# Zeroing row 0 of the DRAM table v_tab at start-up, and the wait for it before the first-row gathers

A Trainium2 kernel in raw Bass, reviewed for correctness before it was run.

## The reference

~~~python
import numpy as np
import jax
import jax.numpy as jnp
def _softmax(x, axis=-1):
    return jax.nn.softmax(x, axis=axis)
def _gelu(x):
    return jax.nn.gelu(x, approximate=True)
def _silu(x):
    return jax.nn.silu(x)
def _sigmoid(x):
    return jax.nn.sigmoid(x)
def _layernorm(x, axis=-1, eps=1e-05):
    m = jnp.mean(x, axis=axis, keepdims=True)
    v = jnp.var(x, axis=axis, keepdims=True)
    return (x - m) / jnp.sqrt(v + eps)
def _scatter_add(tgt, idx, src, axis=0):
    return tgt.at[idx].add(src)
def _segment_sum(src, seg, n):
    return jax.ops.segment_sum(src, seg, n)
kernel_name = 'mk_gnn_preln_d2_gnn_r64_fec763'
def setup_inputs(seed: int=0):
    np.random.seed(seed)
    _w = jnp.asarray
    def _rec_inputs():
        import jax
        import jax.numpy as jnp
        _gk = jax.random.key(seed)
        x = -0.000202 + 1 * jax.random.normal(jax.random.fold_in(_gk, 1), (100000, 128), jnp.float32)
        src = jax.random.randint(jax.random.fold_in(_gk, 2), (50000,), 0, 100000, jnp.int32)
        dst = jax.random.randint(jax.random.fold_in(_gk, 3), (50000,), 0, 100000, jnp.int32)
        _o = jnp.argsort(dst, stable=True)
        src = src[_o]
        dst = dst[_o]
        edge_attr_16 = 0.000254156 + 0.999948 * jax.random.normal(jax.random.fold_in(_gk, 12), (50000, 16), jnp.float32)
        edge_weight = 0.00176116 + 0.999358 * jax.random.normal(jax.random.fold_in(_gk, 14), (50000,), jnp.float32)
        return (x, src, dst, edge_attr_16, edge_weight)
    x, src, dst, edge_attr_16, edge_weight = _rec_inputs()
    def _L0_gnn_setup():
        import jax, jax.numpy as jnp
        import numpy as np
        N, E, D_IN, D_H, D_E, L = (50000, 12500, 128, 128, 16, 3)
        LN_EPS = 1e-05
        key = jax.random.key(seed)
        ks = jax.random.split(key, 8)
        x = jax.random.normal(ks[0], (N, D_IN), jnp.float32)
        edge_index = jax.random.randint(ks[1], (2, E), 0, N, jnp.int32)
        edge_attr = jax.random.normal(ks[2], (E, D_E), jnp.float32)
        s = lambda d: 1.0 / np.sqrt(d)
        lin_w = jax.random.normal(ks[3], (L, D_IN, D_H), jnp.float32) * s(D_IN)
        edge_w1 = jax.random.normal(ks[4], (L, D_E, D_H), jnp.float32) * s(D_E)
        edge_b1 = jnp.zeros((L, D_H), jnp.float32)
        edge_w2 = jax.random.normal(ks[5], (L, D_H, D_H), jnp.float32) * s(D_H)
        edge_b2 = jnp.zeros((L, D_H), jnp.float32)
        bias = jnp.zeros((L, D_H), jnp.float32)
        ln_w = jnp.ones((L, D_H), jnp.float32)
        ln_b = jnp.zeros((L, D_H), jnp.float32)
        return dict(x=x, edge_attr=edge_attr, lin_w=lin_w, edge_w1=edge_w1, edge_b1=edge_b1, edge_w2=edge_w2, edge_b2=edge_b2, bias=bias, ln_w=ln_w, ln_b=ln_b, edge_index=edge_index)
    _L0_gnn_all = _L0_gnn_setup()
    _L0_gnn_in = {k: v for k, v in _L0_gnn_all.items() if k in ('lin_w', 'edge_w1', 'edge_b1', 'edge_w2', 'edge_b2', 'bias', 'ln_w', 'ln_b')}
    del _L0_gnn_all
    def _L1_gnn_setup():
        import jax, jax.numpy as jnp
        import numpy as np
        N_NODES = 50000
        N_PAIRS = 625000
        F = 128
        key = jax.random.key(seed)
        k1, k2, k3, k4, k5 = jax.random.split(key, 5)
        x = jax.random.normal(k1, (N_NODES, F), dtype=jnp.float32)
        alpha_ij = jax.random.normal(k2, (N_PAIRS,), dtype=jnp.float32)
        idx_i = jax.random.randint(k3, (N_PAIRS,), 0, N_NODES, dtype=jnp.int32)
        idx_j = jax.random.randint(k4, (N_PAIRS,), 0, N_NODES, dtype=jnp.int32)
        W = jax.random.normal(k5, (F, F), dtype=jnp.float32) / np.sqrt(F)
        return {'x': x, 'alpha_ij': alpha_ij, 'idx_i': idx_i, 'idx_j': idx_j, 'W': W}
    _L1_gnn_all = _L1_gnn_setup()
    _L1_gnn_in = {k: v for k, v in _L1_gnn_all.items() if k in ('W',)}
    del _L1_gnn_all
    return {'x': x, 'src': src, 'dst': dst, 'edge_attr_16': edge_attr_16, 'edge_weight': edge_weight, 'L0_gnn_lin_w': _L0_gnn_in['lin_w'], 'L0_gnn_edge_w1': _L0_gnn_in['edge_w1'], 'L0_gnn_edge_b1': _L0_gnn_in['edge_b1'], 'L0_gnn_edge_w2': _L0_gnn_in['edge_w2'], 'L0_gnn_edge_b2': _L0_gnn_in['edge_b2'], 'L0_gnn_bias': _L0_gnn_in['bias'], 'L0_gnn_ln_w': _L0_gnn_in['ln_w'], 'L0_gnn_ln_b': _L0_gnn_in['ln_b'], 'L1_gnn_W': _L1_gnn_in['W']}
def reference(x, src, dst, edge_attr_16, edge_weight, L0_gnn_lin_w, L0_gnn_edge_w1, L0_gnn_edge_b1, L0_gnn_edge_w2, L0_gnn_edge_b2, L0_gnn_bias, L0_gnn_ln_w, L0_gnn_ln_b, L1_gnn_W):
    import jax
    import jax.numpy as jnp
    def _L0_gnn_ref(x, edge_attr, lin_w, edge_w1, edge_b1, edge_w2, edge_b2, bias, ln_w, ln_b, edge_index):
        import jax, jax.numpy as jnp
        import numpy as np
        N, E, D_IN, D_H, D_E, L = (50000, 12500, 128, 128, 16, 3)
        LN_EPS = 1e-05
        row, col = (edge_index[0], edge_index[1])
        n = x.shape[0]
        deg = jax.ops.segment_sum(jnp.ones(row.shape, x.dtype), col, num_segments=n)
        dis = jnp.where(deg > 0, jax.lax.rsqrt(jnp.maximum(deg, 1e-30)), 0.0)
        w = dis[row] * dis[col]
        h = x
        for l in range(L):
            hx = h @ lin_w[l]
            ea = jax.nn.relu(edge_attr @ edge_w1[l] + edge_b1[l]) @ edge_w2[l] + edge_b2[l]
            msg = hx[row] * w[:, None] + ea
            out = jax.ops.segment_sum(msg, col, num_segments=n) + bias[l]
            mu = out.mean(-1, keepdims=True)
            var = ((out - mu) ** 2).mean(-1, keepdims=True)
            h = jax.nn.relu((out - mu) * jax.lax.rsqrt(var + LN_EPS) * ln_w[l] + ln_b[l])
        return h
    def _L1_gnn_ref(x, alpha_ij, idx_i, idx_j, W):
        import jax, jax.numpy as jnp
        import numpy as np
        N_NODES = 50000
        N_PAIRS = 625000
        F = 128
        v = jnp.matmul(x, W)
        msg = alpha_ij[:, None] * v[idx_j]
        return jax.ops.segment_sum(msg, segment_ids=idx_i, num_segments=x.shape[0])
    edge_index = jnp.stack([src, dst])
    h = jnp.maximum(_layernorm(x, axis=-1), 0.0)
    x = x + _L0_gnn_ref(h, edge_attr_16, L0_gnn_lin_w, L0_gnn_edge_w1, L0_gnn_edge_b1, L0_gnn_edge_w2, L0_gnn_edge_b2, L0_gnn_bias, L0_gnn_ln_w, L0_gnn_ln_b, edge_index)
    h = jnp.maximum(_layernorm(x, axis=-1), 0.0)
    x = x + _L1_gnn_ref(h, edge_weight, src, dst, L1_gnn_W)
    return x
_drawn_inputs = setup_inputs
def setup_inputs(seed=0):
    import zlib
    import numpy as np
    out = dict(_drawn_inputs(seed))
    spreads = {'L0_gnn_edge_b1': (0.0, 0.1),
     'L0_gnn_edge_b2': (0.0, 0.1),
     'L0_gnn_bias': (0.0, 0.1),
     'L0_gnn_ln_w': (1.0, 0.2),
     'L0_gnn_ln_b': (0.0, 0.1)}
    factors = {}
    for name, (base, spread) in spreads.items():
        noise = np.random.default_rng([zlib.crc32(name.encode()), seed]).standard_normal(out[name].shape)
        drawn = base * np.exp(spread * noise) if base else spread * noise
        out[name] = jnp.asarray(drawn.astype(out[name].dtype))
    for name, factor in factors.items():
        out[name] = (out[name] * factor).astype(out[name].dtype)
    return out
~~~

## The kernel before

This version passed the check below.

Parts that the change does not touch are left out, as marked.

~~~python
import concourse.bass as bass
from concourse import mybir
from contextlib import ExitStack
N = 100000
E = 50000
D = 128
DE = 16
LAYERS = 3
P = 128
GT = 4
GROUPS = -(-E // (P * GT))
ITERS = GROUPS // 2
TILES = GROUPS * GT
EP = TILES * P
GE = GT * P
DUMP = N + 1
ROWS_OUT = DUMP + GE
SKIP = 2 * N
LN_EPS = 1e-5
FAR = 2.0 * EP
RP, CR = 780, 13
CHUNKS = RP // CR
REST = N - P * RP
CW = CR * D
TQ = TILES // GT
# ... lines 26 to 33 left out
def gnn(nc, t):
    f32, i32 = mybir.dt.float32, mybir.dt.int32
    ALU, ACT = mybir.AluOpType, mybir.ActivationFunctionType
    ctx = ExitStack()
    with ctx:
        def sb(name, shape, dt=f32):
            return ctx.enter_context(nc.sbuf_tensor(name, shape, dt))
        def ps(name):
            return ctx.enter_context(nc.psum_tensor(name, [P, GE], f32))
        def sem(name):
            return ctx.enter_context(nc.semaphore(name))
# ... lines 45 to 52 left out
        carry = sb("carry", [3, LAYERS * D])
        zeros = sb("zeros", [P, 2000])
        dst_b = sb("dst_b", [P, TILES], i32)
        dst_b_prev = sb("dst_b_prev", [P, TILES], i32)
# ... lines 57 to 92 left out
        first_v = sb("first_v", [TQ, GT * D])
        attr_s = sb("attr_s", [P, EP // 8])
        root_s = sb("root_s", [P, EP // 8])
        y, ho, x1, v_in, zz = (root_s[:, k * 2 * GE:(k + 1) * 2 * GE] for k in range(5))
        xin = sb("xin", [P, 2 * CW])
        xout = sb("xout", [P, 2 * CW])
        base = sb("base", [P, D])
        stage_idx = sb("stage_idx", [P, 2 * GT], i32)
        stage_idx2 = sb("stage_idx2", [P, 2 * GT], i32)
        stage_idx3 = sb("stage_idx3", [P, 2 * GT], i32)
        stage_row = sb("stage_row", [P, 2 * 2 * GT])
        stage_cols = sb("stage_cols", [P, 2 * 4 * GT])
        gat = sb("gat", [P, 2 * GE])
        rows = sb("rows", [P, 2 * GE], i32)
        rows_src = sb("rows_src", [P, 2 * GE], i32)
        attr = sb("attr", [DE + 1, 2 * GE])
        rank3 = sb("rank3", [3, 2 * GE])
        eq = sb("eq", [P, 2 * GE])
        same_src = attr_s
        rT = sb("rT", [P, GE])
        hT = sb("hT", [P, GE])
        z = sb("z", [P, GE])
        xd = sb("xd", [P, 2 * GE])
        stats = sb("stats", [P, GT * 6])
        mv = sb("mv", [P, 2 * GT * 2])
        sc = sb("sc", [P, 2 * GT * 2])
        eps = sb("eps", [P, 1])
        junk = root_s[:, 0:GT * GE]
        psT, psR, psZ = (ps(n) for n in ("psT", "psR", "psZ"))
        psS = psZ
        psU = [[ps("psU00"), ps("psU01")], [ps("psU10"), ps("psU11")]]
        def sums(q, b, rows=P):
            return psU[q][b % 2][0:rows, (b // 2) * P:(b // 2 + 1) * P]
        def dram(name, shape, dt=f32):
            return nc.dram_tensor(name, shape, dt, kind="Internal").ap()
        node_tab = dram("node_tab", (N, 2))
        attr_d = dram("attr_d", (DE + 1, EP))
        rank3_d = dram("rank3_d", (3, EP))
        dis_d = dram("dis_d", (EP,))
        head_d = dram("head_d", (EP,))
        h_tab = [dram(f"h_tab{l}", (EP + 1, D)) for l in range(2)]
        v_tab = dram("v_tab", (EP + 1, D))
        out = t["out"]
        credits_ = sem("credits_")
        loaded = sem("loaded")
        zeroed = sem("zeroed")
        dve_step = sem("dve_step")
        pool_step = sem("pool_step")
        seam_up = sem("seam_up")
        seam_flat = sem("seam_flat")
        seam_down = sem("seam_down")
        edge_ready = sem("edge_ready")
        edge_stored = sem("edge_stored")
        attr_loaded = sem("attr_loaded")
        attr_scaled = sem("attr_scaled")
        attr_stored = sem("attr_stored")
        turned_loaded = sem("turned_loaded")
        dis_turned = sem("dis_turned")
        tab_zeroed = [sem("tab_zeroed0"), sem("tab_zeroed1")]
        tab_free = [sem("tab_free0"), sem("tab_free1")]
        own_in = [sem("own_in0"), sem("own_in1")]
        own_kept = Count(sem("own_kept"))
        x_in = [sem("x_in0"), sem("x_in1")]
        x_based = Count(sem("x_based"))
        base_out = [sem("base_out0"), sem("base_out1")]
        dup_rows = [sem("dup_rows0"), sem("dup_rows1")]
        dup_done = Count(sem("dup_done"))
        idx_ready = sem("idx_ready")
        staged = sem("staged")
        gathered = [sem("gathered0"), sem("gathered1")]
        xd_in = [sem("xd_in0"), sem("xd_in1")]
        x1_out = [sem("x1_out0"), sem("x1_out1")]
        rows_in = [sem("rows_in0"), sem("rows_in1")]
        stored = [sem("stored0"), sem("stored1")]
        var_ready = sem("var_ready")
        root_ready = sem("root_ready")
        sum_var = Count(sem("sum_var"))
        sum_root = Count(sem("sum_root"))
        row_var = Count(sem("row_var"))
        row_root = Count(sem("row_root"))
        normed = Count(sem("normed"))
        g_ready = Count(sem("g_ready"))
        T_done = Count(sem("T_done"))
        hT_ready = Count(sem("hT_ready"))
        R_done = Count(sem("R_done"))
        rT_ready = Count(sem("rT_ready"))
        Z_done = Count(sem("Z_done"))
        z_ready = Count(sem("z_ready"))
        eq_ready = Count(sem("eq_ready"))
        U_done = Count(sem("U_done"), GT)
        carried = Count(sem("carried"), GT)
        stat_done = Count(sem("stat_done"), GT)
        U_free = Count(sem("U_free"))
        y_ready = Count(sem("y_ready"))
        act_done = Count(sem("act_done"))
        h_ready = Count(sem("h_ready"))
        x1_ready = Count(sem("x1_ready"))
        zz_ready = Count(sem("zz_ready"))
        T2_done = Count(sem("T2_done"))
        zT_ready = Count(sem("zT_ready"))
        V_done = Count(sem("V_done"))
        firsts_in = sem("firsts_in")
        firsts_out = sem("firsts_out")
        added = sem("added")
        v_loaded = [sem("v_loaded0"), sem("v_loaded1")]
        eqs_ready = Count(sem("eqs_ready"))
        M_done = Count(sem("M_done"))
        m_ready = Count(sem("m_ready"))
        C_done = Count(sem("C_done"))
        c_ready = Count(sem("c_ready"))
        def G(l, i, q):
            return i * 2 + (GROUPS * l + q)
        def cut(buf, q, b, w=P):
            return buf[:, (q * GT + b) * w:(q * GT + b + 1) * w]
        def part(buf, q, w=GE):
            return buf[:, q * w:(q + 1) * w]
        block = ctx.enter_context(nc.Block())
        @block.sync
        def _(sp):
            def load(dst, src):
                sp.dma_start(dst, src).then_inc(loaded, 16)
            load(dst_b[:, :], t["dst_b"])
            load(dst_b_prev[:, :], t["dst_b_prev"])
            load(dst_b_next[:, :], t["dst_b_next"])
            for k in range(3):
                load(pos_b[:, k * TILES:(k + 1) * TILES], t["pos_b"][k])
            load(ident[:, :], t["ident"])
            load(src_a[:, :], t["src_a"])
            load(dst_a[:, :], t["dst_a"])
            load(dst_a_prev[:, :], t["dst_a_prev"])
            load(dump_a[:, :], t["dump_a"])
            load(ew_a[:, :], t["ew_a"])
            load(before[:, :], t["before"])
            load(lin_w[:, :].rearrange("p (l d) -> p l d", l=LAYERS), t["lin_w"].rearrange("l p d -> p l d"))
            load(edge_w2[:, :].rearrange("p (l d) -> p l d", l=LAYERS), t["edge_w2"].rearrange("l p d -> p l d"))
            load(edge_w1[:, :].rearrange("p (l d) -> p l d", l=LAYERS), t["edge_w1"].rearrange("l p d -> p l d"))
            load(out_w[:, :], t["out_w"])
            load(ln_w[:, :], t["ln_w"].rearrange("(o l) d -> o (l d)", o=1).broadcast_to([P, LAYERS * D]))
            load(ln_b[:, :], t["ln_b"].rearrange("(o l) d -> o (l d)", o=1).broadcast_to([P, LAYERS * D]))
            load(last_bias[:, :], t["bias"][LAYERS - 1:LAYERS, :].broadcast_to([P, D]))
            load(carry[1:2, :], t["bias"].rearrange("(o l) d -> o (l d)", o=1))
            load(carry[2:3, :], t["edge_b2"].rearrange("(o l) d -> o (l d)", o=1))
            sp.dma_start(attr_s[:, :], t["attr_t"].rearrange("j (c r) -> (j c) r", c=8)).then_inc(attr_loaded, 16)
            sp.wait_ge(zeroed, 1)
            half = N // 2
            for q in range(2):
                sp.dma_start(node_tab[q * half:(q + 1) * half, :].rearrange("(p r) c -> p (r c)", p=50),
                             zeros[0:50, 0:2000]).then_inc(tab_zeroed[q], 16)
            for l in range(2):
                sp.dma_start(h_tab[l][0:1, :], zeros[0:1, 0:D]).then_inc(stored[l], 16)
            sp.wait_ge(edge_ready, 1)
            for dst, src in ((rank3_d[0], goes_on_b), (rank3_d[1], bias_row_b), (rank3_d[2], b2_row_b),
                             (attr_d[DE], root_b), (dis_d, dis_b), (head_d, head_b)):
                sp.dma_start(dst.rearrange("(p c) -> p c", c=TILES), src[:, :]).then_inc(edge_stored, 16)
            sp.wait_ge(edge_stored, 16 * 6)
            for j in range(DE):
                sp.dma_start(root_s[j * 8:(j + 1) * 8, :],
                             attr_d[DE].rearrange("(c r) -> c r", c=8)).then_inc(attr_loaded, 16)
            sp.dma_start(dis_t[:, :].rearrange("t (j p) -> t j p", j=GT),
                         dis_d.rearrange("(j t p) -> t j p", j=GT, p=P)).then_inc(turned_loaded, 16)
            with nc.allow_non_contiguous_dma(reason="one head row for each tile"):
                for j in range(GT):
                    sp.dma_start(first_head[:, j:j + 1],
                                 head_d.rearrange("(j t p) -> j t p", j=GT, p=P)[j, :, 0:1]).then_inc(turned_loaded, 16)
            xv = t["x"][0:P * RP, :].rearrange("(p r) d -> p (r d)", p=P)
            ov = out[0:P * RP, :].rearrange("(p r) d -> p (r d)", p=P)
            with sp.Fori(0, CHUNKS // 2) as i:
                for q in range(2):
                    sp.wait_ge(x_based.sem, x_based.free(i * 2 + q))
                    sp.dma_start(part(xin, q, CW), xv[:, bass.ds((i * 2 + q) * CW, CW)]).then_inc(x_in[q], 16)
                for q in range(2):
                    sp.wait_ge(x_based.sem, x_based.done(i * 2 + q))
                    sp.dma_start(ov[:, bass.ds((i * 2 + q) * CW, CW)], part(xout, q, CW)).then_inc(base_out[q], 16)
            sp.wait_ge(x_based.sem, x_based.free(CHUNKS))
            rest_in = xin[0:REST // 5, 0:5 * D]
            sp.dma_start(rest_in, t["x"][P * RP:N, :].rearrange("(p r) d -> p (r d)", r=5)).then_inc(x_in[0], 16)
            sp.wait_ge(x_based.sem, x_based.done(CHUNKS))
            sp.dma_start(out[P * RP:N, :].rearrange("(p r) d -> p (r d)", r=5),
                         xout[0:REST // 5, 0:5 * D]).then_inc(edge_stored, 16)
            sp.dma_start(out[DUMP:ROWS_OUT, :].rearrange("(p r) d -> p (r d)", p=P),
                         zeros[:, 0:GT * D]).then_inc(edge_stored, 16)
            sp.dma_start(out[N:N + 1, :], zeros[0:1, 0:D]).then_inc(edge_stored, 16)
            with sp.Fori(0, ITERS) as i:
                for q in range(2):
                    sp.wait_ge(dup_done.sem, dup_done.free(i * 2 + q))
                    sp.dma_start(part(rows_src, q), t["src_row"][0:1, bass.ds((i * 2 + q) * GE, GE)]
                                 .broadcast_to([P, GE])).then_inc(dup_rows[q], 16)
            sp.wait_ge(attr_scaled, 1)
            sp.dma_start(attr_d[0:DE].rearrange("j (c r) -> (j c) r", c=8), attr_s[:, :]).then_inc(attr_stored, 16)
            sp.wait_ge(attr_stored, 16)
            for l in range(LAYERS):
                with sp.Fori(0, ITERS) as i:
                    for q in range(2):
                        at = i * (-2 * GE) + (GROUPS - 1 - q) * GE
                        n = G(l, i, q)
                        sp.wait_ge(eq_ready.sem, eq_ready.free(n))
                        sp.wait_ge(U_done.sem, U_done.free(n))
                        sp.dma_start(part(rows, q), t["dst_row"][0:1, bass.ds(at, GE)]
                                     .broadcast_to([P, GE])).then_inc(rows_in[q], 16)
                        sp.dma_start(part(attr, q), attr_d[:, bass.ds(at, GE)]).then_inc(rows_in[q], 16)
                        sp.dma_start(part(rank3, q), rank3_d[:, bass.ds(at, GE)]).then_inc(rows_in[q], 16)
            sp.wait_ge(firsts_in, 16 * GT)
            for j in range(GT):
                sp.dma_start(v_tab[1:EP + 1, :].rearrange("(j t p) d -> j t p d", j=GT, p=P)[j, :, 0, :],
                             first_v[:, j * D:(j + 1) * D]).then_inc(firsts_out, 16)
            sp.wait_ge(firsts_out, 16 * GT)
            with sp.Fori(0, ITERS) as i:
                for q in range(2):
                    n = i * 2 + q
                    at = n * GE
                    sp.wait_ge(eqs_ready.sem, eqs_ready.free(n))
                    sp.wait_ge(M_done.sem, M_done.free(n))
                    sp.dma_start(part(rows, q), t["dst_row"][0:1, bass.ds(at, GE)]
                                 .broadcast_to([P, GE])).then_inc(v_loaded[q], 16)
                    sp.dma_start(part(rows_src, q), t["src_row"][0:1, bass.ds(at, GE)]
                                 .broadcast_to([P, GE])).then_inc(v_loaded[q], 16)
                    sp.dma_start(part(v_in, q).rearrange("p (b d) -> p b d", b=GT),
                                 v_tab[1:EP + 1, :].rearrange("(n p) d -> p n d", p=P)[:, bass.ds(n * GT, GT), :]
                                 ).then_inc(v_loaded[q], 16)
        @block.gpsimd
        def _(pool):
            steps = [0]
            def hold(s, value):
                if isinstance(value, int):
                    pool.wait_ge(s, value)
                    return
                r = pool.to_reg(value)
                pool.wait_ge(credits_, 1)
                pool.wait_ge(s, r)
            def peeled(body):
                body(0, True)
                with pool.Fori(1, ITERS) as i:
                    body(i, False)
            pool.memset(zeros[:, :], 0.0).then_inc(zeroed, 1)
            pool.memset(gat[:, :], 0.0)
            pool.memset(xd[:, :], 0.0)
            pool.memset(stage_row[:, :], 0.0)
            pool.memset(own[:, :], 0.0)
            pool.memset(carry[0:1, :], 0.0).then_inc(pool_step, 1)
            node_bound = pool.to_reg(N - 1)
            tab_bound = pool.to_reg(EP)
            out_bound = pool.to_reg(ROWS_OUT - 1)
            pool.wait_ge(pool_step, 1)
            pool.wait_ge(edge_ready, 1)
            for q in range(2):
                pool.wait_ge(tab_zeroed[q], 16)
            def fill_node_tab(i, first):
                for q in range(2):
                    if not first:
                        hold(tab_free[q], i * (16 * GT))
                    pool.tensor_copy(part(stage_idx, q, GT), node_idx_b[:, bass.ds((i * 2 + q) * GT, GT)])
                    pool.tensor_copy(part(stage_row, q, 2 * GT),
                                     node_row_b[:, bass.ds((i * 2 + q) * (2 * GT), 2 * GT)]).then_inc(staged, 1)
                    hold(staged, i * 2 + (q + 1))
                    for b in range(GT):
                        pool.indirect_dma_start(
                            node_tab[:, :], bass.IndirectOffsetOnAxis(ap=cut(stage_idx, q, b, 1), axis=0),
                            cut(stage_row, q, b, 2), None, bounds_check=node_bound,
                            oob_is_err=False).then_inc(tab_free[q], 16)
            peeled(fill_node_tab)
            for q in range(2):
                pool.wait_ge(tab_free[q], 16 * GT * ITERS)
            with pool.Fori(0, ITERS) as i:
                for q in range(2):
                    hold(own_kept.sem, own_kept.free(i * 2 + q))
                    pool.tensor_copy(part(stage_idx, q, GT),
                                     src_a[:, bass.ds((i * 2 + q) * GT, GT)]).then_inc(staged, 1)
                    hold(staged, i * 2 + (2 * ITERS + q + 1))
                    for b in range(GT):
                        pool.indirect_dma_start(
                            cut(stage_row, q, b, 2), None, node_tab[:, :],
                            bass.IndirectOffsetOnAxis(ap=cut(stage_idx, q, b, 1), axis=0),
                            bounds_check=node_bound, oob_is_err=False).then_inc(own_in[q], 16)
            pool.wait_ge(own_kept.sem, own_kept.done(GROUPS - 1))
            pool.wait_ge(idx_ready, 1)
            steps[0] = 4 * ITERS
            for l in range(LAYERS):
                last = l == LAYERS - 1
                if l:
                    for q in range(2):
                        pool.wait_ge(stored[q], 16 + 16 * ITERS * l)
                if last:
                    for q in range(2):
                        pool.wait_ge(base_out[q], 16 * (CHUNKS // 2))
                    pool.wait_ge(edge_stored, 16 * 9)
                idx = src_a if l == 0 else src_row_idx
                table, bound = (t["x"], node_bound) if l == 0 else (h_tab[l - 1], tab_bound)
                def layer(i, first):
                    for q in range(2):
                        n = G(l, i, q)
                        at = i * (-2 * GT) + (GROUPS - 1 - q) * GT
                        hold(T_done.sem, T_done.free(n))
                        if last:
                            if not first:
                                hold(x1_out[q], i * (16 * GT))
                            pool.tensor_copy(part(stage_idx2, q, GT), dst_a[:, bass.ds(at, GT)])
                            pool.tensor_copy(part(stage_idx3, q, GT), x1_idx[:, bass.ds(at, GT)])
                        pool.tensor_copy(part(stage_idx, q, GT), idx[:, bass.ds(at, GT)]).then_inc(staged, 1)
                        hold(staged, i * 2 + (steps[0] + q + 1))
                        for b in reversed(range(GT)):
                            pool.indirect_dma_start(
                                cut(gat, q, b), None, table[:, :],
                                bass.IndirectOffsetOnAxis(ap=cut(stage_idx, q, b, 1), axis=0),
                                bounds_check=bound, oob_is_err=False).then_inc(gathered[q], 16)
                        if last:
                            for b in range(GT):
                                pool.indirect_dma_start(
                                    cut(xd, q, b), None, t["x"][:, :],
                                    bass.IndirectOffsetOnAxis(ap=cut(stage_idx2, q, b, 1), axis=0),
                                    bounds_check=node_bound, oob_is_err=False).then_inc(xd_in[q], 16)
                    if last:
                        for q in range(2):
                            hold(x1_ready.sem, x1_ready.done(i * 2 + q))
                            for b in range(GT):
                                pool.indirect_dma_start(
                                    out[:, :], bass.IndirectOffsetOnAxis(ap=cut(stage_idx3, q, b, 1), axis=0),
                                    cut(x1, q, b), None, bounds_check=node_bound,
                                    oob_is_err=False).then_inc(x1_out[q], 16)
                peeled(layer)
                steps[0] += 2 * ITERS
            for q in range(2):
                pool.wait_ge(stored[q], 16 + 16 * ITERS * LAYERS)
                pool.wait_ge(x1_out[q], 16 * GT * ITERS)
            for j in range(GT):
                pool.indirect_dma_start(
                    first_v[:, j * D:(j + 1) * D], None, v_tab[:, :],
                    bass.IndirectOffsetOnAxis(ap=first_idx[:, j:j + 1], axis=0),
                    bounds_check=tab_bound, oob_is_err=False).then_inc(firsts_in, 16)
            def add_messages(i, first):
                for q in range(2):
                    n = i * 2 + q
                    hold(c_ready.sem, c_ready.done(n))
                    if q or not first:
                        hold(added, n * (16 * GT))
                    pool.tensor_copy(part(stage_idx, 0, GT), add_idx[:, bass.ds(n * GT, GT)]).then_inc(staged, 1)
                    hold(staged, n + (steps[0] + 1))
                    for b in range(GT):
                        pool.indirect_dma_start(
                            out[:, :], bass.IndirectOffsetOnAxis(ap=cut(stage_idx, 0, b, 1), axis=0),
                            cut(ho, q, b), None, bounds_check=out_bound,
                            oob_is_err=True, compute_op=ALU.add).then_inc(added, 16)
            peeled(add_messages)
            pool.wait_ge(added, 16 * GT * GROUPS)
        @block.vector
        def _(dve):
            v = nc.vector
            chain = [0]
            def link(ins):
                chain[0] += 1
                ins.then_inc(dve_step, 1)
                dve.wait_ge(dve_step, chain[0])
            for c in (sum_var, sum_root, row_var, row_root, own_kept, x_based, dup_done, normed, g_ready, T_done, hT_ready, R_done, rT_ready,
                      Z_done, z_ready, eq_ready, U_done, carried, stat_done, U_free, y_ready, act_done, h_ready,
                      x1_ready, zz_ready, T2_done, zT_ready, V_done, eqs_ready, M_done, m_ready, C_done,
                      c_ready):
                dve.sem_inc(c.sem, c.credit)
            dve.sem_inc(credits_, 1)
            v.memset(eps[:, :], LN_EPS)
            dve.wait_ge(loaded, 16 * 22)
            pos1, tile0, tile1 = (pos_b[:, k * TILES:(k + 1) * TILES] for k in range(3))
            v.tensor_tensor(is_head_b[:, :], dst_b[:, :], dst_b_prev[:, :], ALU.not_equal)
            link(v.tensor_tensor(is_tail_b[:, :], dst_b[:, :], dst_b_next[:, :], ALU.not_equal))
            v.tensor_tensor(tmp_b[:, :], is_head_b[:, :], pos1, ALU.mult)
            link(v.scalar_tensor_tensor(tail_b[:, :], pos1, -FAR, is_tail_b[:, :], ALU.add, ALU.mult))
            link(v.tensor_scalar(tail_b[:, :], tail_b[:, :], FAR, None, ALU.add))
            v.tensor_tensor_scan(head_b[:, :], tmp_b[:, :], tmp_b[:, :], 0.0, ALU.max, ALU.max)
            link(v.tensor_tensor_scan(tail_b[:, ::-1], tail_b[:, ::-1], tail_b[:, ::-1], FAR, ALU.min, ALU.min))
            v.tensor_copy(seam[:, 0:1], head_b[:, TILES - 1:TILES])
            v.tensor_copy(seam[:, 1:2], tail_b[:, 0:1]).then_inc(seam_up, 1)
            dve.wait_ge(seam_flat, 1)
            v.tensor_copy(seam_row[0:1, 0:P], psS[0:1, 0:P])
            link(v.tensor_copy(seam_row[0:1, P:2 * P], psS[0:1, P:2 * P]))
            v.memset(seam_row[0:1, 2 * P:2 * P + 1], 0.0)
            v.memset(seam_row[0:1, 4 * P - 1:4 * P], FAR)
            v.tensor_tensor_scan(seam_row[0:1, 2 * P + 1:3 * P], seam_row[0:1, 0:P - 1], seam_row[0:1, 0:P - 1],
                                 0.0, ALU.max, ALU.max)
            v.tensor_tensor_scan(seam_row[0:1, 3 * P:4 * P - 1][:, ::-1], seam_row[0:1, P + 1:2 * P][:, ::-1],
                                 seam_row[0:1, P + 1:2 * P][:, ::-1], FAR, ALU.min, ALU.min).then_inc(seam_up, 1)
            dve.wait_ge(seam_down, 1)
            link(v.tensor_copy(seam[:, 2:4], psS[:, 2 * P:2 * P + 2]))
            v.tensor_scalar(head_b[:, :], head_b[:, :], seam[:, 2:3], None, ALU.max)
            link(v.tensor_scalar(tail_b[:, :], tail_b[:, :], seam[:, 3:4], None, ALU.min))
            link(v.scalar_tensor_tensor(deg_b[:, :], tail_b[:, :], 1.0, head_b[:, :], ALU.add, ALU.subtract))
            v.engine_nop().then_inc(var_ready, 1)
            dve.wait_ge(root_ready, 1)
            link(v.reciprocal(dis_b[:, :], root_b[:, :]))
            v.tensor_tensor(goes_on_b[:, :], tail_b[:, :], tile1, ALU.is_gt)
            v.tensor_tensor(tmp_b[:, :], head_b[:, :], tile0, ALU.max)
            link(v.tensor_tensor(b2_row_b[:, :], tail_b[:, :], tile1, ALU.min))
            link(v.scalar_tensor_tensor(b2_row_b[:, :], b2_row_b[:, :], 1.0, tmp_b[:, :], ALU.add, ALU.subtract))
            v.tensor_tensor(b2_row_b[:, :], b2_row_b[:, :], root_b[:, :], ALU.mult)
            link(v.tensor_scalar(bias_row_b[:, :], goes_on_b[:, :], -1.0, 1.0, ALU.mult, ALU.add))
            v.tensor_tensor(bias_row_b[:, :], bias_row_b[:, :], root_b[:, :], ALU.mult)
            row2 = node_row_b[:, :].rearrange("p (c k) -> p c k", k=2)
            v.tensor_copy(row2[:, :, 0], pos1)
            v.tensor_copy(row2[:, :, 1], deg_b[:, :])
            link(v.scalar_tensor_tensor(tmp_b[:, :], dst_b[:, :], -float(SKIP), is_head_b[:, :], ALU.add, ALU.mult))
            v.tensor_scalar(node_idx_b[:, :], tmp_b[:, :], float(SKIP), None, ALU.add).then_inc(edge_ready, 1)
            cc = cols[:, :].rearrange("p (c k) -> p c k", k=4)
            co = cols_out[:, :].rearrange("p (c k) -> p c k", k=4)
            v.tensor_copy(cc[:, :, 0], dst_a[:, :])
            v.tensor_copy(co[:, :, 0], dst_a[:, :])
            v.tensor_copy(co[:, :, 2], src_a[:, :])
            v.tensor_copy(src_f[:, :], src_a[:, :])
            v.tensor_copy(co[:, :, 3], ew_a[:, :])
            link(v.tensor_tensor(is_head_a[:, :], dst_a[:, :], dst_a_prev[:, :], ALU.not_equal))
            link(v.tensor_copy(co[:, :, 1], is_head_a[:, :]))
            v.memset(co[0:1, :, 1], 1.0)
            link(v.scalar_tensor_tensor(tmp_a[:, :], dst_a[:, :], -float(SKIP), is_head_a[:, :], ALU.add, ALU.mult))
            link(v.tensor_scalar(x1_idx[:, :], tmp_a[:, :], float(SKIP), None, ALU.add))
            dve.wait_ge(turned_loaded, 16 * (GT + 1))
            v.tensor_copy(first_idx[:, :], first_head[:, :])
            dve.wait_ge(dis_turned, 1)
            link(v.tensor_copy(cc[:, :, 1], psR[:, 0:TILES]))
            v.tensor_tensor(cc[:, :, 2], cc[:, :, 1], cc[:, :, 1], ALU.mult)
            dve.wait_ge(attr_loaded, 16 * (DE + 1))
            v.tensor_tensor(attr_s[:, :], attr_s[:, :], root_s[:, :], ALU.mult).then_inc(attr_scaled, 1)
            L2 = slice((LAYERS - 1) * D, LAYERS * D)
            link(v.bn_stats(stats[:, 0:6], last_bias[:, :]))
            link(v.bn_aggr(mv[:, 0:2], stats[:, 0:6]))
            v.engine_nop().then_inc(var_ready, 1)
            dve.wait_ge(root_ready, 2)
            link(v.reciprocal(sc[:, 0:1], sc[:, 2:3]))
            link(v.scalar_tensor_tensor(base[:, :], last_bias[:, :], mv[:, 0:1], ln_w[:, L2], ALU.subtract, ALU.mult))
            link(v.scalar_tensor_tensor(base[:, :], base[:, :], sc[:, 0:1], ln_b[:, L2], ALU.mult, ALU.add))
            link(v.tensor_scalar(base[:, :], base[:, :], 0.0, None, ALU.max))
            def add_base(q, parts, n):
                xi = xin[0:parts, q * CW:q * CW + n * D].rearrange("p (r d) -> p r d", d=D)
                xo = xout[0:parts, q * CW:q * CW + n * D].rearrange("p (r d) -> p r d", d=D)
                bb = base[0:parts, :].rearrange("p (o d) -> p o d", o=1).broadcast_to([parts, n, D])
                return v.tensor_tensor(xo, xi, bb, ALU.add)
            for q in range(2):
                dve.wait_ge(x_in[q], 16)
                add_base(q, P, CR).then_inc(x_based.sem, 1)
            with dve.Fori(1, CHUNKS // 2) as i:
                for q in range(2):
                    dve.wait_ge(x_in[q], i * 16 + 16)
                    dve.wait_ge(base_out[q], i * 16)
                    add_base(q, P, CR).then_inc(x_based.sem, 1)
            dve.wait_ge(x_in[0], 16 * (CHUNKS // 2 + 1))
            dve.wait_ge(base_out[0], 16 * (CHUNKS // 2))
            add_base(0, REST // 5, 5).then_inc(x_based.sem, 1)
            with dve.Fori(0, ITERS) as i:
                for q in range(2):
                    n = i * 2 + q
                    dve.wait_ge(dup_rows[q], i * 16 + 16)
                    dve.wait_ge(dup_done.sem, dup_done.done(n) - 1)
                    for b in range(GT):
                        ins = v.scalar_tensor_tensor(
                            junk[:, b * GE:(b + 1) * GE], part(rows_src, q), src_f[:, bass.ds(n * GT + b, 1)],
                            before[:, b * GE:(b + 1) * GE], ALU.is_equal, ALU.mult,
                            accum_out=earlier[:, bass.ds(n * GT + b, 1)])
                    ins.then_inc(dup_done.sem, 1)
            dve.wait_ge(dup_done.sem, dup_done.done(GROUPS - 1))
            v.tensor_tensor(tmp_a[:, :], src_f[:, :], dump_a[:, :], ALU.subtract)
            link(v.tensor_scalar(earlier[:, :], earlier[:, :], 0.0, None, ALU.is_equal))
            link(v.tensor_tensor(tmp_a[:, :], tmp_a[:, :], earlier[:, :], ALU.mult))
            link(v.tensor_tensor(add_idx[:, :], tmp_a[:, :], dump_a[:, :], ALU.add))
            dve.wait_ge(own_kept.sem, own_kept.done(GROUPS - 1))
            ow = own[:, :].rearrange("p (c k) -> p c k", k=2)
            v.tensor_copy(src_row_idx[:, :], ow[:, :, 0])
            v.tensor_scalar(earlier[:, :], ow[:, :, 1], 0.0, None, ALU.is_gt)
            v.tensor_scalar(tmp_a[:, :], ow[:, :, 1], 1e-30, None, ALU.max).then_inc(var_ready, 1)
            dve.wait_ge(root_ready, 3)
            link(v.reciprocal(tmp_a[:, :], tmp_a[:, :]))
            link(v.tensor_tensor(cc[:, :, 3], tmp_a[:, :], earlier[:, :], ALU.mult))
            v.engine_nop().then_inc(idx_ready, 1)
            for l in range(LAYERS):
                first, last = l == 0, l == LAYERS - 1
                LW = slice(l * D, (l + 1) * D)
                K = 6 if first or last else 3
                start = chain[0]
                with dve.Fori(0, ITERS) as i:
                    for q in range(2):
# ... lines 567 to 665 left out
        def _(act):
# ... lines 667 to 683 left out
            for l in range(LAYERS):
                first, last = l == 0, l == LAYERS - 1
                table = v_tab if last else h_tab[l]
                with act.Fori(0, ITERS) as i:
                    for q in range(2):
# ... lines 689 to 750 left out
        def _(pe):
            T = nc.tensor
            pe.wait_ge(credits_, 1)
            pe.wait_ge(loaded, 16 * 22)
            pe.wait_ge(seam_up, 1)
            T.transpose(psS[0:1, 0:P], seam[:, 0:1], ident[:, :])
# ... lines 757 to 765 left out
            for l in range(LAYERS):
                first, last = l == 0, l == LAYERS - 1
                LW = slice(l * D, (l + 1) * D)
# ... lines 769 to 837 left out
def kernel(x, src, dst, edge_attr_16, edge_weight, L0_gnn_lin_w, L0_gnn_edge_w1, L0_gnn_edge_b1, L0_gnn_edge_w2,
# ... lines 839 to 857 left out
    arrays = {
# ... lines 859 to 861 left out
        "dump_a": lay_a(np.tile(np.arange(GE, dtype=np.float32) + DUMP, GROUPS)),
# ... lines 863 to 874 left out
    t = {k: nc.dram_tensor(f"in_{k}", a.shape, mb.dt.from_np(a.dtype), kind="ExternalInput").ap()
         for k, a in arrays.items()}
    t["out"] = nc.dram_tensor("out", (ROWS_OUT, D), mb.dt.float32, kind="ExternalOutput").ap()
# ... lines 878 to 881 left out
~~~

## The change

The two h_tab tables have their spare row 0 cleared from the zeros tile at start-up, while v_tab does not. The change gives v_tab the same treatment with one more 512-byte store on the SP queue. The store is counted on the existing start-up semaphore, and the gpsimd engine waits for the new total before it gathers first rows out of v_tab. No new semaphore is needed and the arithmetic is untouched.

~~~diff
--- before.py
+++ after.py
@@ -239,8 +239,9 @@
                 sp.dma_start(node_tab[q * half:(q + 1) * half, :].rearrange("(p r) c -> p (r c)", p=50),
                              zeros[0:50, 0:2000]).then_inc(tab_zeroed[q], 16)
             for l in range(2):
                 sp.dma_start(h_tab[l][0:1, :], zeros[0:1, 0:D]).then_inc(stored[l], 16)
+            sp.dma_start(v_tab[0:1, :], zeros[0:1, 0:D]).then_inc(loaded, 16)
             sp.wait_ge(edge_ready, 1)
             for dst, src in ((rank3_d[0], goes_on_b), (rank3_d[1], bias_row_b), (rank3_d[2], b2_row_b),
                              (attr_d[DE], root_b), (dis_d, dis_b), (head_d, head_b)):
                 sp.dma_start(dst.rearrange("(p c) -> p c", c=TILES), src[:, :]).then_inc(edge_stored, 16)
@@ -412,8 +413,9 @@
                 steps[0] += 2 * ITERS
             for q in range(2):
                 pool.wait_ge(stored[q], 16 + 16 * ITERS * LAYERS)
                 pool.wait_ge(x1_out[q], 16 * GT * ITERS)
+            pool.wait_ge(loaded, 16 * 23)
             for j in range(GT):
                 pool.indirect_dma_start(
                     first_v[:, j * D:(j + 1) * D], None, v_tab[:, :],
                     bass.IndirectOffsetOnAxis(ap=first_idx[:, j:j + 1], axis=0),
~~~

## The check

The check is the build for the chip, then a run in the instruction-level simulator with its race detector on. The run must end, and the outputs must be finite and agree with the reference within bounds. The ways it can end:

A. it passes
B. a data race: two accesses to the same memory (SBUF, PSUM or DRAM) that nothing orders, a PSUM bank conflict among them
C. a semaphore race: a wait that different increments can meet, or an increment or clear that is not ordered with a wait and can change what the wait sees
D. deadlock or hang: instructions wait on each other for ever, whether the build finds the cycle, the simulator stops, or the run times out
E. NaN or inf turns up in an output or on the way
F. wrong values: finite, but they differ from the reference by more than the check allows
G. a read of memory that was never written or still holds another tile's data, or an access out of bounds
H. the build refuses the kernel: no space, an operand or instruction that the hardware rules do not allow, or a check of the builder such as low-precision accumulation
I. the chip stops the program with an error

## The review, before the run

**Semaphore `loaded`, the main risk.** The `load(...)` calls are three dst_b variants, three pos_b slices, ident, src_a, dst_a, dst_a_prev, dump_a, ew_a, before, lin_w, edge_w2, edge_w1, out_w, ln_w, ln_b, last_bias and two carry rows. That makes 22, or 352 counts. Before the change 352 was the final total, so `dve.wait_ge(loaded, 16 * 22)` and `pe.wait_ge(loaded, 16 * 22)` each meant that every load had landed.

The new line `sp.dma_start(v_tab[0:1, :], zeros[0:1, 0:D]).then_inc(loaded, 16)` raises the total to 368. The two waits at 352 stay. A wait at 352 out of 368 is unambiguous only if the 23rd DMA cannot increment before the other 22 have finished, or before both waits have passed.

**What orders the 23rd DMA.** Ahead of it in the SP stream stands only `sp.wait_ge(zeroed, 1)`, which the gpsimd memset of `zeros` satisfies. SP never waits on `loaded`. The next wait, `sp.wait_ge(edge_ready, 1)`, would have given the ordering: DVE raises edge_ready after its own `loaded` wait and after `seam_flat`, which appears to come from the tensor engine's seam transposes. The new DMA is issued before that wait, so it can be in flight together with all 22 loads.

Being on the same SP queue does not help. The Trainium skill page "DMA: Bandwidth & Descriptors" says that completion is not FIFO per issuing engine, and that two in-flight DMAs on one semaphore can fill each other's count.

**Worked case.** Suppose 21 loads are done, giving 336, and `carry[2:3, :]` or the broadcast `ln_w` is still moving. The one-row v_tab store adds 16 and `loaded` reads 352. DVE and PE then proceed with one load missing. Partial counts do the same: a DMA on few engines posts most of its 16 counts at once. The wait at 352 can therefore be met by different sets of increments, which is what a semaphore check rejects whether or not this run's timing shows stale data. The data consequence would be an unordered read of, say, `dst_b` or `ident`.

The rest of the kernel avoids this shape. `edge_stored` gets its last three increments only after SP has waited for `16 * 6`. `attr_loaded`, `turned_loaded` and `firsts_in` are waited on only at their totals. Streamed loads use one semaphore per parity.

**The gpsimd wait.** `pool.wait_ge(loaded, 16 * 23)` is the exact total of 368. It orders the store before the gathers from `v_tab[:, :]`. This wait is sound.

**Deadlock.** The 23rd DMA depends only on `zeroed`, which gpsimd raises first. All three waits are reachable and no cycle appears.

**Data on v_tab.** Row 0 is written once. The other visible write to v_tab goes to `v_tab[1:EP + 1, :]`, from `first_v`. The last-layer store in the scalar engine is in omitted lines, and it should leave row 0 alone because that is the spare row. SP reads back `v_tab[1:EP + 1, :]`. No overlap is seen.

**Data on zeros.** gpsimd writes it once, and `sp.wait_ge(zeroed, 1)` precedes the read. It is never written again in the code shown.

**Shapes and dtype.** Source and destination are both `[1, 128]` fp32, and a DRAM store from one partition is legal. The h_tab lines directly above use the same form.

**Numerics.** `first_idx` comes from head positions in the `pos1` numbering, and row 0 holds zeros at most. Values do not change if ordering holds.

**Least trusted place.** The two unchanged waits at `16 * 22`, now that `loaded` has a 23rd unordered contributor. The scalar engine's omitted prologue may hold a third such wait.

Chances: A 9%, B 5%, C 82%, D 1%, E 1%, F 1%, G 1%, H 0%, I 0%.

Forecast: C.

## The result

The version failed with a semaphore race.

~~~text
SemaphoreRace: DVE (I-879) waits for semaphore $101 loaded >= 352, which can be met by SP (I-52) (incremented it to 16), SP (I-53) (incremented it to 32), SP (I-54) (incremented it to 48), SP (I-55) (incremented it to 64), SP (I-56) (incremented it to 80), SP (I-57) (incremented it to 96), SP (I-58) (incremented it to 112), SP (I-59) (incremented it to 128), SP (I-60) (incremented it to 144), SP (I-61) (incremented it to 160), SP (I-62) (incremented it to 176), SP (I-63) (incremented it to 192), SP (I-64) (incremented it to 208), SP (I-65) (incremented it to 224), SP (I-66) (incremented it to 240), SP (I-67) (incremented it to 256), SP (I-68) (incremented it to 272), SP (I-69) (incremented it to 288), SP (I-70) (incremented it to 304), SP (I-71) (incremented it to 320), SP (I-72) (incremented it to 336), SP (I-73) (incremented it to 352) and also by SP (I-53) (incremented it to 32), SP (I-54) (incremented it to 48), SP (I-55) (incremented it to 64), SP (I-56) (incremented it to 80), SP (I-57) (incremented it to 96), SP (I-58) (incremented it to 112), SP (I-59) (incremented it to 128), SP (I-60) (incremented it to 144), SP (I-61) (incremented it to 160), SP (I-62) (incremented it to 176), SP (I-63) (incremented it to 192), SP (I-64) (incremented it to 208), SP (I-65) (incremented  [cut]
~~~

## The repair

A later version passed the same check. Against the failing version:

~~~diff
--- before.py
+++ after.py
@@ -130,18 +130,19 @@
         rank3_d = dram("rank3_d", (3, EP))
         dis_d = dram("dis_d", (EP,))
         head_d = dram("head_d", (EP,))
         h_tab = [dram(f"h_tab{l}", (EP + 1, D)) for l in range(2)]
         v_tab = dram("v_tab", (EP + 1, D))
         out = t["out"]
         credits_ = sem("credits_")
         loaded = sem("loaded")
         zeroed = sem("zeroed")
+        v_zeroed = sem("v_zeroed")
         dve_step = sem("dve_step")
         pool_step = sem("pool_step")
         seam_up = sem("seam_up")
         seam_flat = sem("seam_flat")
         seam_down = sem("seam_down")
         edge_ready = sem("edge_ready")
         edge_stored = sem("edge_stored")
         attr_loaded = sem("attr_loaded")
         attr_scaled = sem("attr_scaled")
@@ -234,19 +235,19 @@
             load(carry[2:3, :], t["edge_b2"].rearrange("(o l) d -> o (l d)", o=1))
             sp.dma_start(attr_s[:, :], t["attr_t"].rearrange("j (c r) -> (j c) r", c=8)).then_inc(attr_loaded, 16)
             sp.wait_ge(zeroed, 1)
             half = N // 2
             for q in range(2):
                 sp.dma_start(node_tab[q * half:(q + 1) * half, :].rearrange("(p r) c -> p (r c)", p=50),
                              zeros[0:50, 0:2000]).then_inc(tab_zeroed[q], 16)
             for l in range(2):
                 sp.dma_start(h_tab[l][0:1, :], zeros[0:1, 0:D]).then_inc(stored[l], 16)
-            sp.dma_start(v_tab[0:1, :], zeros[0:1, 0:D]).then_inc(loaded, 16)
+            sp.dma_start(v_tab[0:1, :], zeros[0:1, 0:D]).then_inc(v_zeroed, 16)
             sp.wait_ge(edge_ready, 1)
             for dst, src in ((rank3_d[0], goes_on_b), (rank3_d[1], bias_row_b), (rank3_d[2], b2_row_b),
                              (attr_d[DE], root_b), (dis_d, dis_b), (head_d, head_b)):
                 sp.dma_start(dst.rearrange("(p c) -> p c", c=TILES), src[:, :]).then_inc(edge_stored, 16)
             sp.wait_ge(edge_stored, 16 * 6)
             for j in range(DE):
                 sp.dma_start(root_s[j * 8:(j + 1) * 8, :],
                              attr_d[DE].rearrange("(c r) -> c r", c=8)).then_inc(attr_loaded, 16)
             sp.dma_start(dis_t[:, :].rearrange("t (j p) -> t j p", j=GT),
@@ -408,19 +409,19 @@
                                 pool.indirect_dma_start(
                                     out[:, :], bass.IndirectOffsetOnAxis(ap=cut(stage_idx3, q, b, 1), axis=0),
                                     cut(x1, q, b), None, bounds_check=node_bound,
                                     oob_is_err=False).then_inc(x1_out[q], 16)
                 peeled(layer)
                 steps[0] += 2 * ITERS
             for q in range(2):
                 pool.wait_ge(stored[q], 16 + 16 * ITERS * LAYERS)
                 pool.wait_ge(x1_out[q], 16 * GT * ITERS)
-            pool.wait_ge(loaded, 16 * 23)
+            pool.wait_ge(v_zeroed, 16)
             for j in range(GT):
                 pool.indirect_dma_start(
                     first_v[:, j * D:(j + 1) * D], None, v_tab[:, :],
                     bass.IndirectOffsetOnAxis(ap=first_idx[:, j:j + 1], axis=0),
                     bounds_check=tab_bound, oob_is_err=False).then_inc(firsts_in, 16)
             def add_messages(i, first):
                 for q in range(2):
                     n = i * 2 + q
                     hold(c_ready.sem, c_ready.done(n))
~~~

## Which parts matter

Each of these was run through the same check:

- only the part of the repair at lines 139 to 139 (from `dve_step = sem("dve_step")`) of the failing version: failed with a semaphore race, as before
- the repair without its part at lines 243 to 243 (from `sp.dma_start(v_tab[0:1, :], zeros[0:1, 0:D]).then_inc(loaded, 16)`) of the failing version: failed with a semaphore race, as before
- the repair without its part at lines 417 to 417 (from `pool.wait_ge(loaded, 16 * 23)`) of the failing version: deadlocked ("DeadlockException: Deadlock detected! / simulate(): machine quiescent with 9 timeline(s) still parked — deadlock: /   core 0 I-1712: parked on SemWait { wait: SyncWait { sync_type: semaphore, id: 173, ant_name: Some("v_loaded0"), wait_mode: sem_ge_reg, wait_value: None, wait_reg: Some("DVE_tmp_1709") }, receive_overhead_ns: 11 }")

## Why

**The lines at fault.** The change adds `sp.dma_start(v_tab[0:1, :], zeros[0:1, 0:D]).then_inc(loaded, 16)`. It leaves `dve.wait_ge(loaded, 16 * 22)` and `pe.wait_ge(loaded, 16 * 22)` as they were. Before the change exactly 22 `load(...)` calls fed `loaded`, so 352 was the final total and could only mean that all had landed. With a 23rd contributor the total is 368, and any 22 of the 23 reach 352.

**Order of events.** SP issues the 22 loads and never waits on `loaded`. It then passes `sp.wait_ge(zeroed, 1)`, which depends only on a gpsimd memset, and issues the two node_tab stores, the two h_tab stores and the new store. Only after that does it reach `sp.wait_ge(edge_ready, 1)`. That is the wait that would have placed the store after the DVE wait on `loaded`, because DVE raises `edge_ready` later in its own stream. As written, nothing holds the store back until the loads have finished or DVE has passed.

**The message.** DVE waits for `loaded >= 352`. The first set of increments runs from I-52 to I-73, which is 22 instructions, counted to 16, 32 and so on up to 352. These match the 22 loads in code order, so I-52 is the load of `dst_b`. The second set begins at I-53 and so omits I-52. To reach 352 without I-52 it needs another 16, and the only other contributor in the code shown is the v_tab store. The printed text is cut before that entry, so its presence there is inferred.

**What the repair does.** Line 243 moves the store's increment to `v_zeroed`. `loaded` again totals 352, and both old waits stand at a full total. `v_zeroed` receives one increment of 16 and is waited on at 16. This cures the fault, because each wait now names one fixed set of DMAs.

The runs of parts agree:

- Declaring `v_zeroed` alone leaves the race.
- The repair without line 243 also leaves the race, so the gpsimd wait was not its cause.
- The repair without line 417 deadlocks instead, and its printed message names no race.

In that last run `loaded` can reach only 352. On gpsimd, `pool.wait_ge(loaded, 16 * 23)` stands before the gathers that increment `firsts_in`. On SP, `sp.wait_ge(firsts_in, 16 * GT)` stands before the loads that increment `v_loaded`. DVE, later still, waits on `v_loaded0`, the one parked wait that is printed. So DVE waits for SP, SP waits for gpsimd, and gpsimd waits for a count that no instruction supplies.

Line 417 therefore belongs to the repair as the matching half of line 243. The declaration is needed only so that the name exists; the repair without it was not run.

**Not settled.** Whether the PE wait would be reported as well is not shown, since the visible message names only DVE. The scalar engine's omitted lines may hold another wait on `loaded`. The version before the change passed without zeroing row 0, so the check did not need the store. Issuing the store after `edge_ready` on the shared semaphore was not run.

## On a chip

It could do harm on a chip: the Trainium skill page on DMA bandwidth and descriptors reports that completion is not FIFO per issuing engine and that two in-flight DMAs sharing one semaphore can let a wait pass before the earlier data has landed, with stale reads seen on trn2. Here DVE or PE could then read a load such as `dst_b` or `ident` too early. The store comes after the `zeroed` wait and four other stores, so the window may be narrow, and no chip run of this kernel is shown.

## The review in hindsight

The review was right. The deciding step was to count the 22 `load(...)` calls, set 352 against the new total of 368, and then ask what stood between those loads and the new store in SP's stream. It found only `sp.wait_ge(zeroed, 1)` and noted that `edge_ready` comes one line too late.

Its worked case dropped `carry[2:3, :]` or `ln_w`; the tool's second set drops I-52, the first load. Any one of the 22 serves, so the argument is the same. It also judged `pool.wait_ge(loaded, 16 * 23)` sound as an exact total. The run that kept the old store increment but moved the gpsimd wait still failed with the race, which agrees with placing the fault in the waits at 352.

## What to carry to other kernels

When a DMA is added to an existing semaphore, list every wait on that semaphore and check that each still stands at a total which only one set of increments can reach. For a wait left at its old value below the new total, check what holds the added DMA back until that wait has passed or until the DMAs it counts have landed; sharing an issuing queue does not give that order. Giving the new DMA its own semaphore leaves the old totals as they were, but the increment and its wait must move together: here, moving only the wait left the race and moving only the increment deadlocked.
